# A change to a kernel

A Trainium2 kernel in raw Bass. Each change is traced through the code before it is run; then its result is given, and at the end why.

## The kernel

This version passes the check below. Parts that the changes do not touch are left out, as marked.

~~~python
from contextlib import ExitStack
import concourse.bass as bass
from concourse import mybir
ALU = mybir.AluOpType
ACT = mybir.ActivationFunctionType
AX_X = mybir.AxisListType.X
F32 = mybir.dt.float32
BF16 = mybir.dt.bfloat16
U32 = mybir.dt.uint32
P = 128
D = 128
EPS = 1e-5
TWO_ONES = 1.0 + 0x3F80 / 2.0 ** 23
def wait(eng, sem, value):
    if isinstance(value, int):
        if value > 0:
            eng.wait_ge(sem, value)
    else:
        eng.wait_ge(sem, value)
# ... lines 20 to 43 left out
def attention_phase(nc, ctx, sems, psum, x_in, x_all, w, consts, NB):
    C = x_in.shape[1] // P
    T = x_in.shape[1]
# ... lines 47 to 57 left out
    def sb(name, shape, dt=F32):
        return ctx.enter_context(nc.sbuf_tensor(name, shape, dt))
    def sem(name):
        return ctx.enter_context(nc.semaphore(name))
    q_stack = [sb(f"q_stack{i}", [P, NP, T], BF16) for i in range(2)]
    k_stack = [sb(f"k_stack{i}", [P, NP, T], BF16) for i in range(2)]
    v_pad = [sb(f"v_pad{i}", [P, C, H, 32]) for i in range(2)]
    probs = sb("probs", [P, 2 * 4 * C, T])
    RING = 3
    q_parts = sb("q_parts", [P, 3, T], BF16)
    k_parts = sb("k_parts", [P, 3, T], BF16)
    q_rest = sb("q_rest", [P, T])
    k_rest = sb("k_rest", [P, T])
    neg_max = [sb(f"neg_max{i}", [P, C, 4, 2]) for i in range(2)]
    max_parts = sb("max_parts", [P, C, 2, MROWS, 4], BF16)
    max_rows = sb("max_rows", [MROWS * 8, T], BF16)
# ... lines 74 to 86 left out
    znT = sb("znT", [P, T])
    outT = [sb(f"outT{i}", [P, T]) for i in range(2)]
    rowsum_inv = sb("rowsum_inv", [P, C * 4 * 2])
    o_nat = sb("o_nat", [P, C, 2, 8, HD])
    oT = sb("oT", [P, T])
# ... lines 92 to 101 left out
    yT = sb("yT", [P, T], BF16)
# ... lines 103 to 105 left out
    score_ps = psum[0:2]
    st_ps = psum[2:4]
    acc = psum[4]
    misc = psum[5]
    misc_bf = misc[:, 0:T // 2].bitcast(BF16)
# ... lines 111 to 118 left out
    def live(i, off):
        return not isinstance(i, int) or 0 <= i + off < NB
# ... lines 121 to 128 left out
    def tensor(pe, i, par, extra=None, steps=range(32)):
        def score_max(p, c):
# ... lines 131 to 137 left out
            for h in (1, 0):
                rows = slice(64 * h, 64 * h + KROWS)
                mm = nc.tensor.matmul(score_ps[c % 2][:, h, :], q_stack[bpar][rows, j, c * P:(c + 1) * P],
                                      k_stack[bpar][rows, j, :], start=True, stop=True)
            mm.then_inc(s["max_ps"], 1)
# ... lines 143 to 152 left out
        def prob_v(slot, half):
# ... lines 154 to 165 left out
            cols = slice(half * (T // 2), (half + 1) * (T // 2))
            for g in range(4):
                mm = nc.tensor.matmul(acc[32 * g:32 * g + 32, cols], v_pad[bpar][:, kc, 4 * a + g, :],
# ... lines 169 to 171 left out
            if half == 1:
                mm.then_inc(s["pv_done"], 1)
        def transpose4(src, ident, out, n, done):
            for c in range(C):
                mm = nc.tensor.transpose(out[0:n, c * P:(c + 1) * P], src(c), ident)
            mm.then_inc(done, 1)
# ... lines 178 to 187 left out
        def tokens(n, src, weight, chunks, done):
            for c in chunks:
                mm = nc.tensor.matmul(misc[:, c * D:(c + 1) * D], src[:, c * P:(c + 1) * P], weight[:, :],
                                      start=True, stop=True)
            if C - 1 in chunks:
                mm.then_inc(done, 1)
        def features(n, half):
            cols = slice(half * (T // 2), (half + 1) * (T // 2))
            mm = nc.tensor.matmul(bank_of(n, i)[:, cols], w[n][:, :], znT[:, cols], start=True, stop=True)
            if half == 1:
                mm.then_inc(s[n + "_ps"], 1)
# ... lines 199 to 333 left out
    def vector(dve, i, par, extra=None, steps=range(32)):
        def divide(u, b):
# ... lines 336 to 343 left out
            nc.vector.tensor_tensor(
                o_nat[:, :, u], o[:, :, 0:HD].rearrange("p (c g) d -> p c g d", c=C),
                rowsum_inv[:, :].rearrange("p (c g) -> p c g", c=C).unsqueeze(3).to_broadcast([P, C, 8, HD]),
                ALU.mult).then_inc(s["o_nat_ready"], 1)
        def split_max(half, b):
# ... lines 349 to 354 left out
            nc.vector.tensor_tensor(max_parts[:, :, :, 1], m, max_parts[:, :, :, 0], ALU.subtract)\
                .then_inc(s["max_split"], 1)
        def behind(u):
            q = s["quant_step"]
            b = i - 2
            if u == 0 and live(i, -2):
                wait(dve, q, 9 * b + 5)
                nc.vector.tensor_scalar(y_absmax[:, :], y_absmax[:, :], 464.0, 464.0, ALU.max, ALU.subtract)\
# ... lines 363 to 377 left out
            if u == 10 and live(i, -1):
# ... lines 379 to 381 left out
                nc.vector.tensor_tensor(att[:, :, :].rearrange("p c d -> p (c d)"), misc[:, :],
                                        z_res[:, :, :].rearrange("p c d -> p (c d)"), ALU.add)\
# ... lines 384 to 406 left out
            if u == 26 and live(i, -1):
                wait(dve, q, 9 * b + 2)
                nc.vector.tensor_tensor(y_sum[:, :], y_scaled[:, :], y_grid[:, :], ALU.add).then_inc(q, 1)
            if u == 27 and live(i, 1):
                split_max(0, i + 1)
            if u == 28 and live(i, -1):
                wait(dve, q, 9 * b + 3)
                wait(dve, s["yT_ps"], b)
                nc.vector.tensor_tensor(y_q[:, :, :].rearrange("p c d -> p (c d)"), y_sum[:, :], y_grid[:, :],
                                        ALU.subtract).then_inc(q, 1)
            if u == 30 and live(i, -1):
                nc.vector.tensor_reduce(y_absmax[:, :], y_scaled[:, :].rearrange("p (c d) -> p c d", c=C), AX_X,
# ... lines 419 to 425 left out
        for p in range(NP):
            j, b = (p + LEAD) % NP, (i if p < NP - LEAD else i + 1)
            for c in range(C):
                if C * p + c not in steps:
                    continue
                if live(b, 0):
# ... lines 432 to 434 left out
                    nc.vector.tensor_reduce(neg_max[j // 4][:, c, j % 4, :], score_ps[c % 2][:, :, :], AX_X, ALU.max,
# ... lines 436 to 443 left out
    def per_token(x):
        return x.unsqueeze(2).to_broadcast([P, C, D])
    PARTS = ("z_res", "zn", "x1", "f_b", "y", "split", "x2")
    def pool(gp, i, par, extra=None, parts=PARTS):
        TT, TS = nc.gpsimd.tensor_tensor, nc.gpsimd.tensor_scalar
# ... lines 449 to 453 left out
        def split(n, parts, rest):
            b = i + 2
            wait_apart(gp, s[n + "_hi"], 2 * (b + 1), past_wait)
            TT(rest[:, :], rest[:, :], parts[:, 0, :], ALU.subtract).then_inc(s[n + "_lo"], 1)
# ... lines 458 to 460 left out
            TT(parts[:, 2, :], rest[:, :], parts[:, 1, :], ALU.subtract).then_inc(s[n + "_lo"], 1)
        if "z_res" in parts and live(i, -1):
# ... lines 463 to 465 left out
            TT(z_res[:, :, :], x_of(b), per_token(mean_rs[:, b, 0, :]), ALU.subtract).then_inc(q, 1)
# ... lines 467 to 469 left out
            TT(z_res[:, :, :], z_res[:, :, :], consts["b_proj"][:, :].unsqueeze(1).to_broadcast([P, C, D]),
               ALU.add).then_inc(q, 1)
        if extra:
            extra()
        if "zn" in parts and live(i, 2):
# ... lines 475 to 477 left out
            TS(t(0), mv_a[:, :, 1], EPS, None, ALU.add).then_inc(q, 1)
# ... lines 479 to 486 left out
            TS(t(3), t(2), EPS, None, ALU.add).then_inc(q, 1)
# ... lines 488 to 492 left out
            TT(centred[:, :, :], x_of(b), per_token(mean_rs[:, b, 0, :]), ALU.subtract).then_inc(q, 1)
# ... lines 494 to 496 left out
        if "x1" in parts and live(i, -1):
# ... lines 498 to 500 left out
            TS(t(0), mv_b[:, :, 1], EPS, None, ALU.add).then_inc(q, 1)
# ... lines 502 to 506 left out
            for c in range(C):
                TS(att_c[:, c, :], att[:, c, :], tiny[:, 2, c:c + 1], tiny[:, 1, c:c + 1], ALU.add, ALU.mult)\
                    .then_inc(q, 1)
            wait_apart(gp, q, at0 + 7, past_wait)
            TT(x_of(b), x_of(b), att_c[:, :, :], ALU.add).then_inc(q, 1)
        if "f_b" in parts and live(i, -2):
# ... lines 513 to 515 left out
            TT(f_b[:, :, :], f_bf[:, :, :], consts["ffn_bias"][:, :].unsqueeze(1).to_broadcast([P, C, D]), ALU.add)\
                .then_inc(s["ffn_biased"], 1)
        if "y" in parts and live(i, -1):
# ... lines 519 to 521 left out
            TS(t(0), mv_c[:, :, 1], EPS, None, ALU.add).then_inc(q, 1)
            TT(att_c[:, :, :], x_of(b), per_token(mv_c[:, :, 0]), ALU.subtract).then_inc(q, 1)
# ... lines 524 to 535 left out
        if "x2" in parts and live(i, -2):
# ... lines 537 to 542 left out
            TT(f_c[:, :, :], f_b[:, :, :], per_token(tiny_bf[:, 0, :]), ALU.subtract).then_inc(q, 1)
            TS(tiny_bf[:, 2, :], tiny_bf[:, 1, :], EPS, None, ALU.add).then_inc(q, 1)
# ... lines 545 to 549 left out
            TT(t(7), t(6), poison[:, :], ALU.add).then_inc(q, 1)
# ... lines 551 to 553 left out
            TT(x_of(b), x_of(b), f_c[:, :, :], ALU.add).then_inc(q, 2)
# ... lines 555 to 604 left out
def hawk_moe_phase(nc, ctx, sems, psum, x_all, slots, padded, acc_y, spare, ahead, w, consts, out, NB, T):
    C = T // P
    E = consts["rev"].shape[2]
    CAPACITY = 100
    TAPS = 4
    assert NB * C <= 256
    def sb(name, shape, dt=F32):
        return ctx.enter_context(nc.sbuf_tensor(name, shape, dt))
    two = lambda n: slots[:, n:n + 2, :]
    one = lambda n: slots[:, n, :]
    grown, h, gh = (two(n) for n in (0, 2, 4))
    xn2, t, h4, y, xn2T, h4T = (one(n) for n in range(6, 12))
    conv, gate_g = (two(12), two(14)), (two(16), two(18))
    tan_f, inp, alpha, beta = (two(n) for n in (20, 22, 24, 26))
    zx = (one(28), one(29))
    xn = one(30)
    xT_pad = spare[:, 0:T + TAPS - 1]
    xT = xT_pad[:, TAPS - 1:]
    xc_pad = padded[:, 0:T + TAPS - 1]
    stats = {n: (sb(f"bn_{n}", [P, C, 6]), sb(f"mv_{n}", [P, C, 2])) for n in ("t", "x3", "y")}
    h_sum = sb("h_sum", [P, C])
    EARLY = NB - 2
    bn_x2 = [sb(f"bn_x2_{k}", [P, C, 6]) for k in range(2)]
    mv_x2 = ahead[:, 0:NB * C * 2].rearrange("p (b c s) -> p b c s", b=NB, c=C)
    rs_x2 = ahead[:, NB * C * 2:NB * C * 6].rearrange("p (n b c) -> p n b c", n=4, b=NB)
    rs = {n: sb(f"rs_{n}", [P, 3, C]) for n in ("h", "t", "x3", "y")}
    top = sb("top", [P, 8, C])
    exps = sb("exps", [P, C, E])
    shifted = sb("shifted", [P, C, E])
    ranked = sb("ranked", [P, C, E])
    placed = sb("placed", [P, C, E])
# ... lines 636 to 649 stand in the diff
    def live(i, off):
        return not isinstance(i, int) or 0 <= i + off < NB
    PAIR0 = [("forget", -1, s["tanf_ready"], 2, 2), ("xc", 0, s["conv_init"], 2, 2), ("gate", 0, s["gate_ready"], 1, 1)]
    PAIR1 = [("inp", -1, s["inp_tanh"], 2, 2), ("mg", -2, s["mg_ready"], 1, 1), ("mx", -2, s["grown_ready"], 1, 1)]
    BANK_T = [("xT", 0, s["xT_ready"], 1, 1), ("xn2T", -2, s["xn2T_ready"], 1, 1), ("h4T", -3, s["h4T_ready"], 1, 1)]
    BANK_Y = [("y", -4, s["y_ready"], 1, 1), ("shrink", -3, s["t_ready"], 1, 1)]
    def x2_stats(dve, b):
        wait(dve, sems["x2_step"], 10 * (b + 1))
        raw_stats(nc, bn_x2[b % 2], lambda c: x_all[:, b, c * D:(c + 1) * D], s["stat_x2_raw"], C)
        wait(dve, s["stat_x2_raw"], C * (b + 1))
        for c in range(C):
            nc.vector.bn_aggr(mv_x2[:, b, c, :], bn_x2[b % 2][:, c, :]).then_inc(s["stat_x2"], 1)
    def root_x(gp, b):
        wait_apart(gp, s["stat_x2"], C * (b + 1), past_wait)
        nc.gpsimd.tensor_tensor(rs_x2[:, 2, b, :], mv_x2[:, b, :, 1], consts["pow"][:, 0, :], ALU.pow)\
            .then_inc(s["root_x"], 1)
    def roots_z(gp, b):
        TT, TS = nc.gpsimd.tensor_tensor, nc.gpsimd.tensor_scalar
        q, at = s["rs_x2_step"], 4 * b
        wait_apart(gp, s["stat_x2"], C * (b + 1), past_wait)
        TS(rs_x2[:, 0, b, :], mv_x2[:, b, :, 1], EPS, None, ALU.add).then_inc(q, 1)
        TT(rs_x2[:, 3, b, :], mv_x2[:, b, :, 0], consts["pow"][:, 2, :], ALU.mult).then_inc(q, 1)
        wait_apart(gp, q, at + 2, past_wait)
        TT(rs_x2[:, 1, b, :], rs_x2[:, 0, b, :], consts["pow"][:, 0, :], ALU.pow).then_inc(q, 1)
        wait_apart(gp, q, at + 3, past_wait)
        TT(rs_x2[:, 3, b, :], rs_x2[:, 3, b, :], rs_x2[:, 1, b, :], ALU.mult).then_inc(q, 1)
    def normed_x(gp, b):
        TT = nc.gpsimd.tensor_tensor
        per_token = lambda x: x.unsqueeze(2).to_broadcast([P, C, D])
# ... lines 679 to 681 left out
        TT(rows(xn), rows(x_all[:, b, :]), per_token(mv_x2[:, b, :, 0]), ALU.subtract).then_inc(s["xn_step"], 1)
# ... lines 683 to 687 left out
    def tensor(pe, i, par, between=None, drain=False):
        def transpose4(src, done):
            for c in range(C):
                mm = nc.tensor.transpose(bank_t[:, c * P:(c + 1) * P], src[:, c * P:(c + 1) * P],
                                         consts["ident"][:, :])
            mm.then_inc(done, 1)
        def two_chunks(dst, weight, first, src, done):
            K = len(src)
            for n in range(2):
                for k in range(K):
                    mm = nc.tensor.matmul(dst[:, n, :], weight[:, k, (first + n) * P:(first + n + 1) * P], src[k],
                                          start=(k == 0), stop=(k == K - 1))
            mm.then_inc(done, 1)
        def natural(dst, src, weight, done):
            for c in range(C):
                for k in range(2):
                    mm = nc.tensor.matmul(dst[:, c * D:(c + 1) * D], src[:, k, c * P:(c + 1) * P], weight[:, k, :],
                                          start=(k == 0), stop=(k == 1))
            mm.then_inc(done, 1)
        def forget_or_inp(name, dst, uses, first, b):
            cv = conv[(par + 1) & 1]
            wait(pe, s["conv_init"], 2 * (b + 1))
            wait(pe, s["conv_step"], (TAPS - 1) * (b + 1))
            bank_free(pe, i, live, uses, name)
            two_chunks(dst, w["gates"], first, [cv[:, k, :] for k in range(2)], s[name + "_ps"])
        def routed(i, free=None):
            if live(i, -4):
                b = i - 4
                wait(pe, s["h4T_ready"], b + 1)
                wait(pe, s["top_step"], 2 * b)
# ... lines 718 to 733 stand in the diff
            if live(i, -1):
                forget_or_inp("forget", pair0, PAIR0, 0, i - 1)
        def wout(i):
            if live(i, -2):
                b = i - 2
                wait(pe, s["xh_ready"], b)
                for k in range(2):
                    wait(pe, s["gh_ready"], 2 * b + k + 1)
                    for c in range(C):
                        mm = nc.tensor.matmul(bank_o[:, c * D:(c + 1) * D], gh[:, k, c * P:(c + 1) * P], w["out"][:, k, :],
                                              start=(k == 0 and c == 0), stop=(k == 1), skip_group_check=True)
                mm.then_inc(s["wout_ps"], 1)
        def shrink(i, free=None):
            if live(i, -3):
                b = i - 3
                wait(pe, s["grown_ready"], b + 1)
                if free:
# ... lines 751 to 756 stand in the diff
                wait(pe, s["xn_ready"], i + 1)
                if free:
                    wait(pe, *free)
                else:
                    bank_free(pe, i, live, BANK_T, "xT")
                transpose4(xn, s["xT_ps"])
        def gate_in(i):
            if live(i, -1):
                forget_or_inp("inp", pair1, PAIR1, 2, i - 1)
        def xn2_t(i, free=None):
            if live(i, -2):
                b = i - 2
                wait(pe, s["xn2_ready"], b + 1)
                if free:
                    wait(pe, *free)
                else:
                    bank_free(pe, i, live, BANK_T, "xn2T")
                transpose4(xn2, s["xn2T_ps"])
        def convolved(i, free=None):
            if live(i, 0):
                wait(pe, s["xT_ready"], i + 1)
                if free:
                    wait(pe, *free)
                else:
                    bank_free(pe, i, live, PAIR0, "xc")
                for tap in range(TAPS):
                    nc.tensor.matmul(pair0[:, 0, :], w["in_tap"][:, tap, :], xT_pad[:, tap:tap + T],
                                     start=(tap == 0), stop=(tap == TAPS - 1))
                nc.tensor.matmul(pair0[:, 1, :], w["in"][:, 0, 3 * P:4 * P], xT, start=True, stop=True)\
                    .then_inc(s["xc_ps"], 1)
        def cumulated(i):
            if live(i, -4):
                b = i - 4
                wait(pe, s["route_step"], 5 * b + 3)
                wait(pe, s["count_step"], 2 * b)
                wait(pe, s["place_step"], 3 * b)
# ... lines 793 to 799 stand in the diff
                nc.tensor.matmul(cum_ps, consts["ones"][:, :], counts[:, :].unsqueeze(1).to_broadcast([P, C, E]),
                                 start=False, stop=True, skip_group_check=True).then_inc(s["cum_ready"], 1)
        def grow_gate(i, free=None):
            if live(i, -2):
                b = i - 2
                wait(pe, s["xn2T_ready"], b + 1)
                if free:
                    wait(pe, *free)
                else:
                    bank_free(pe, i, live, PAIR1, "mg")
                two_chunks(pair1, w["grow"], 0, [xn2T], s["mg_ps"])
        def gate(i, free=None):
            if live(i, 0):
                if free:
                    wait(pe, *free)
                else:
                    bank_free(pe, i, live, PAIR0, "gate")
                two_chunks(pair0, w["in"], 0, [xT], s["gate_ps"])
        def h4_t(i, free=None):
            if live(i, -3):
                b = i - 3
                wait(pe, s["h4_ready"], C * (b + 1))
                if free:
                    wait(pe, *free)
                else:
                    bank_free(pe, i, live, BANK_T, "h4T")
                transpose4(h4, s["h4T_ps"])
        def grow_mul(i, free=None):
            if live(i, -2):
                if free:
                    wait(pe, *free)
                else:
                    bank_free(pe, i, live, PAIR1, "mx")
                two_chunks(pair1, w["grow"], 2, [xn2T], s["mx_ps"])
        if drain:
            routed(NB)
            forget(NB)
            cumulated(NB)
            gate_in(NB)
            wout(NB)
            shrink(NB)
            xn2_t(NB)
            wout(NB + 1)
            grow_gate(NB)
            grow_mul(NB)
            xn2_t(NB + 1, (s["xn2T_ready"], NB - 1))
            shrink(NB + 1, (s["t_ready"], NB - 2))
            grow_gate(NB + 1)
            h4_t(NB, (s["xn2T_ready"], NB))
            grow_mul(NB + 1)
            routed(NB + 1, (s["t_ready"], NB - 1))
            shrink(NB + 2, (s["y_ready"], NB - 2))
            cumulated(NB + 1)
            h4_t(NB + 1, (s["h4T_ready"], NB - 2))
            routed(NB + 2, (s["t_ready"], NB))
            h4_t(NB + 2)
            cumulated(NB + 2)
            routed(NB + 3, (s["y_ready"], NB - 1))
            cumulated(NB + 3)
        else:
            routed(i)
            forget(i)
            point(between, i, "forget")
            wout(i)
            shrink(i)
            x_t(i)
            gate_in(i)
            point(between, i, "inp")
            xn2_t(i)
            convolved(i)
            point(between, i, "conv")
            cumulated(i)
            grow_gate(i)
            gate(i)
            point(between, i, "gate")
            h4_t(i)
            grow_mul(i)
    def scalar(act, i, par, between=None, drain=False):
        A = nc.scalar.activation
        def route_exps(i):
            if live(i, -4):
                b = i - 4
                wait(act, s["top_step"], 2 * (b + 1))
                wait(act, s["route_step"], 5 * b)
                A(exps[:, :, :], shifted[:, :, :], ACT.Exp).then_inc(s["exps_ready"], 1)
        def decay(i):
            if live(i, -1):
# ... lines 887 to 889 left out
                for n in range(2):
                    A(tan_f[:, n, :], pair0[:, n, :], ACT.Tanh, bias=consts["b_half"][:, n:n + 1], scale=0.5)\
# ... lines 892 to 914 left out
        def x_t(i):
            if live(i, 0):
                wait(act, s["xT_ps"], i + 1)
                wait(act, s["gate_ps"], i)
                A(xT, bank_t[:, :], ACT.Copy, scale=consts["gamma1"][:, 0:1]).then_inc(s["xT_ready"], 1)
# ... lines 920 to 929 left out
        def gate_in(i):
            if live(i, -1):
                b = i - 1
                wait(act, s["inp_ps"], b + 1)
                for n in range(2):
                    A(inp[:, n, :], pair1[:, n, :], ACT.Tanh, bias=consts["b_half"][:, 2 + n:3 + n], scale=0.5)\
                        .then_inc(s["inp_tanh"], 1)
        def xn2_t(i):
            if live(i, -2):
# ... lines 939 to 941 left out
                A(xn2T, bank_t[:, :], ACT.Copy, scale=consts["gamma2"][:, 0:1]).then_inc(s["xn2T_ready"], 1)
        def convolved(i):
            par = i % 2
            if live(i, 0):
                wait(act, s["xc_ps"], i + 1)
                wait(act, s["conv_step"], (TAPS - 1) * i)
                A(xc_pad[:, TAPS - 1:], pair0[:, 1, :], ACT.Copy).then_inc(s["xc_copied"], 1)
                wait(act, s["inp_ps"], i - 1)
                wait(act, s["u_ready"], i - 1)
                A(conv[par][:, 1, :], pair0[:, 1, :], ACT.Identity, bias=consts["conv_b"][:, 1:2],
                  scale=consts["conv_w"][:, 1, TAPS - 1:TAPS]).then_inc(s["conv_init"], 1)
                A(conv[par][:, 0, :], pair0[:, 0, :], ACT.Identity, bias=consts["conv_b"][:, 0:1])\
                    .then_inc(s["conv_init"], 1)
        def grow_gelu(i):
            if live(i, -2):
# ... lines 957 to 959 left out
                A(grown, pair1[:, :, :], ACT.Gelu).then_inc(s["mg_ready"], 1)
        def h4_t(i):
            if live(i, -3):
                b = i - 3
                wait(act, s["h4T_ps"], b + 1)
                wait(act, s["y_ps"], b)
                A(h4T, bank_t[:, :], ACT.Copy).then_inc(s["h4T_ready"], 1)
        def gate(i):
            par = i % 2
            if live(i, 0):
                wait(act, s["gate_ps"], i + 1)
                wait(act, s["gh_ready"], 2 * (i - 1))
                A(gate_g[par], pair0[:, :, :], ACT.Gelu).then_inc(s["gate_ready"], 1)
# ... lines 973 to 1026 left out
    def vector(dve, i, par, between=None, drain=False):
        TT, TS, STT = nc.vector.tensor_tensor, nc.vector.tensor_scalar, nc.vector.scalar_tensor_tensor
        chunk = lambda x: (lambda c: x[:, c * D:(c + 1) * D])
        x_chunk = lambda b: (lambda c: x_all[:, b, c * D:(c + 1) * D])
        par1 = (par + 1) & 1
        def raw(which, name, src):
            raw_stats(nc, stats[which][0], src, s[f"stat_{name}_raw"], C)
        def aggregate(which, name, b):
            mean_var(nc, dve, *stats[which], s[f"stat_{name}_raw"], s[f"stat_{name}"], C, b, past_wait)
        def scaled(dst, src, mv, r, done):
            for c in range(C):
                TS(dst[:, c * D:(c + 1) * D], src(c), mv[:, c, 0:1], r[:, c:c + 1], ALU.subtract, ALU.mult)\
                    .then_inc(done, 1)
        def taps(which):
            q, at = s["conv_step"], (TAPS - 1) * i
            for tap in which:
                if tap == 0:
                    wait(dve, s["xc_copied"], i + 1)
                    wait(dve, s["conv_init"], 2 * i + 1)
                else:
                    wait(dve, q, at + tap)
                STT(conv[par][:, 1, :], xc_pad[:, tap:tap + T], consts["conv_w"][:, 1, tap:tap + 1],
                    conv[par][:, 1, :], ALU.mult, ALU.add).then_inc(q, 1)
        def routed(i):
            if live(i, -4):
                b = i - 4
                wait(dve, s["y_ps"], b + 1)
                if i > NB + 1:
# ... lines 1055 to 1073 stand in the diff
            wait(dve, s["rs_y_step"], 5 * (b + 1))
            scaled(y, chunk(y), stats["y"][1], rs["y"][:, 2, :], s["yn_part"])
            wait(dve, s["yn_part"], C * (i - NB))
            TT(x_all[:, b, :], x_all[:, b, :], y, ALU.add).then_inc(s["x4_ready"], 1)
        def ranks(i):
            if live(i, -4):
                b = i - 4
                q, at = s["route_step"], 5 * b
                wait(dve, s["top_step"], 2 * (b + 1))
                STT(ranked[:, :, :], shifted[:, :, :], 0.0, consts["rev"][:, :, :], ALU.is_ge, ALU.mult).then_inc(q, 1)
                wait(dve, q, at + 1)
                nc.vector.tensor_reduce(top[:, 1, :], ranked[:, :, :], AX_X, ALU.max).then_inc(q, 1)
                wait(dve, q, at + 2)
                wait(dve, s["cum_ready"], b)
                wait(dve, s["place_step"], 3 * b)
                TT(chosen[:, :, :], consts["rev"][:, :, :], top[:, 1, :].unsqueeze(2).to_broadcast([P, C, E]),
                   ALU.is_equal).then_inc(q, 1)
        def sum_h(i):
            par = i % 2
            if live(i, -2):
                b = i - 2
                wait(dve, s["wout_ps"], b + 1)
                wait(dve, s["z3_ready"], C * (b + 1))
                TT(zx[par], zx[par], bank_o[:, :], ALU.add).then_inc(s["xh_ready"], 1)
        def sum_t(i):
            par1 = (i + 1) % 2
            if live(i, -3):
# ... lines 1101 to 1103 left out
                TT(t, zx[par1], bank_y[:, :], ALU.add).then_inc(s["t_ready"], 1)
# ... lines 1105 to 1112 left out
        def exps_sum(i):
            if live(i, -4):
# ... lines 1115 to 1117 left out
                nc.vector.tensor_reduce(top[:, 2, :], exps[:, :, :], AX_X, ALU.add).then_inc(q, 1)
        def exps_inv(i):
            if live(i, -4):
# ... lines 1121 to 1123 left out
                wait(dve, s["rs_y_step"], 5 * b)
                nc.vector.reciprocal(top[:, 3, :], top[:, 2, :]).then_inc(q, 1)
# ... lines 1126 to 1130 left out
        def counts_of(i):
            if live(i, -4):
# ... lines 1133 to 1135 left out
                nc.vector.tensor_reduce(counted[:, :], chosen[:, :, :].rearrange("p c e -> p e c"), AX_X, ALU.add)\
# ... lines 1137 to 1145 left out
        def gated_in(i):
            par1 = (i + 1) % 2
            if live(i, -1):
# ... lines 1149 to 1151 left out
                STT(inp, inp, 1.0, conv[par1], ALU.add, ALU.mult).then_inc(s["u_ready"], 1)
        def place(i):
            if live(i, -4):
# ... lines 1155 to 1157 left out
                TT(placed[:, :, :], chosen[:, :, :], cum_ps.rearrange("p (c e) -> p c e", e=E), ALU.mult).then_inc(q, 1)
        def place_sum(i):
            if live(i, -4):
# ... lines 1161 to 1163 left out
                nc.vector.tensor_reduce(top[:, 6, :], placed[:, :, :], AX_X, ALU.add).then_inc(q, 1)
                wait(dve, s["count_step"], 2 * b + 1)
                TT(counts[:, :], counts[:, :], counted[:, :], ALU.add).then_inc(s["count_step"], 1)
                wait(dve, q, at + 2)
                wait(dve, s["rs_y_step"], 5 * b)
                STT(top[:, 7, :], top[:, 6, :], float(CAPACITY), top[:, 3, :], ALU.is_le, ALU.mult).then_inc(q, 1)
# ... lines 1170 to 1172 left out
        def norm_x3(i):
            if live(i, -3):
                b = i - 3
                wait(dve, s["rs_x3_step"], 2 * (b + 1))
                wait(dve, s["h4T_ps"], b)
                scaled(h4, x_chunk(b), stats["x3"][1], rs["x3"][:, 1, :], s["h4_ready"])
# ... lines 1179 to 1181 left out
        def scan(i):
            if live(i, -1):
# ... lines 1184 to 1189 left out
                for n in range(2):
                    nc.vector.tensor_tensor_scan(h[:, n, :], alpha[:, n, :], inp[:, n, :], 0.0, ALU.mult, ALU.add)\
                        .then_inc(s["h_ready"], 1)
        def grow_mul(i):
            if live(i, -2):
# ... lines 1195 to 1197 left out
                TT(grown, grown, pair1[:, :, :], ALU.mult).then_inc(s["grown_ready"], 1)
# ... lines 1199 to 1279 left out
    def pool(gp, i, par, between=None, drain=False):
        TT, TS = nc.gpsimd.tensor_tensor, nc.gpsimd.tensor_scalar
        half_neg = consts["pow"][:, 0, :]
        per_token = lambda x: x.unsqueeze(2).to_broadcast([P, C, D])
        rows = lambda x: x.rearrange("p (c d) -> p c d", c=C)
        def rsqrt(name, b):
            q, mv, r = s[f"rs_{name}_step"], stats[name][1], rs[name]
            wait_apart(gp, s[f"stat_{name}"], C * (b + 1), past_wait)
            TS(r[:, 0, :], mv[:, :, 1], EPS, None, ALU.add).then_inc(q, 1)
            wait_apart(gp, q, 2 * b + 1, past_wait)
            TT(r[:, 1, :], r[:, 0, :], half_neg, ALU.pow).then_inc(q, 1)
        def x4(b):
            wait_apart(gp, s["yn_ready"], b + 1, past_wait)
            TT(x_all[:, b, :], x_all[:, b, :], acc_y, ALU.add).then_inc(s["x4_ready"], 1)
# ... lines 1294 to 1317 left out
        def x3_sum(i):
            if live(i, -3):
                b = i - 3
                wait_apart(gp, s["tn_ready"], C * (b + 1), past_wait)
                TT(x_all[:, b, :], x_all[:, b, :], t, ALU.add).then_inc(s["x3_ready"], 1)
# ... lines 1323 to 1328 left out
        def routed_root(i):
            if live(i, -4):
                b = i - 4
                q, at = s["rs_y_step"], 5 * b
                wait_apart(gp, s["route_step"], 5 * (b + 1), past_wait)
                TT(top[:, 4, :], top[:, 3, :], top[:, 3, :], ALU.mult).then_inc(q, 1)
                wait_apart(gp, q, at + 1, past_wait)
                wait_apart(gp, s["stat_y"], C * (b + 1), past_wait)
                TT(top[:, 5, :], top[:, 4, :], stats["y"][1][:, :, 1], ALU.mult).then_inc(q, 1)
                wait_apart(gp, q, at + 2, past_wait)
                TS(rs["y"][:, 0, :], top[:, 5, :], EPS, None, ALU.add).then_inc(q, 1)
# ... lines 1340 to 1344 left out
                TT(rows(acc_y), rows(y), per_token(stats["y"][1][:, :, 0]), ALU.subtract).then_inc(s["yc_ready"], 1)
        def routed_sum(i):
            if live(i, -4):
                b = i - 4
                wait_apart(gp, s["place_step"], 3 * (b + 1), past_wait)
                wait_apart(gp, s["rs_y_step"], 5 * b + 4, past_wait)
                TT(rs["y"][:, 2, :], rs["y"][:, 1, :], top[:, 7, :], ALU.mult).then_inc(s["rs_y_step"], 1)
# ... lines 1352 to 1354 left out
                wait_apart(gp, s["rs_y_step"], 5 * (b + 1), past_wait)
# ... lines 1356 to 1404 left out
    def early_tensor(pe, u):
        if u == 14:
            wait(pe, s["xn_ready"], 1)
            wait(pe, sems["max_read"], 32 * NB)
            for c in range(C):
                mm = nc.tensor.transpose(pair1[:, 0, c * P:(c + 1) * P], xn[:, c * P:(c + 1) * P], consts["ident"][:, :])
            mm.then_inc(s["xT_ps"], 1)
# ... lines 1412 to 1414 left out
        if 17 <= u < 17 + TAPS:
            tap = u - 17
            nc.tensor.matmul(pair0[:, 0, :], w["in_tap"][:, tap, :], xT_pad[:, tap:tap + T],
                             start=(tap == 0), stop=(tap == TAPS - 1))
        if u == 17 + TAPS:
            nc.tensor.matmul(pair0[:, 1, :], w["in"][:, 0, 3 * P:4 * P], xT, start=True, stop=True)\
                .then_inc(s["xc_ps"], 1)
        if u in (27, 28):
# ... lines 1423 to 1425 left out
            mm = nc.tensor.matmul(pair0[:, n, :], w["in"][:, 0, n * P:(n + 1) * P], xT, start=True, stop=True)
            if n == 1:
                mm.then_inc(s["gate_ps"], 1)
    def early_scalar(act, u):
        A = nc.scalar.activation
        if u == 15:
            wait(act, s["xT_ps"], 1)
            A(xT, pair1[:, 0, :], ACT.Copy, scale=consts["gamma1"][:, 0:1]).then_inc(s["xT_ready"], 1)
        if u == 23:
            wait(act, s["xc_ps"], 1)
            A(xc_pad[:, TAPS - 1:], pair0[:, 1, :], ACT.Copy).then_inc(s["xc_copied"], 1)
        if u == 24:
            A(conv[0][:, 1, :], pair0[:, 1, :], ACT.Identity, bias=consts["conv_b"][:, 1:2],
              scale=consts["conv_w"][:, 1, TAPS - 1:TAPS]).then_inc(s["conv_init"], 1)
        if u == 25:
            A(conv[0][:, 0, :], pair0[:, 0, :], ACT.Identity, bias=consts["conv_b"][:, 0:1])\
                .then_inc(s["conv_init"], 1)
        if u == 31:
            wait(act, s["gate_ps"], 1)
            A(gate_g[0], pair0[:, :, :], ACT.Gelu).then_inc(s["gate_ready"], 1)
    def early_vector(dve, u):
# ... lines 1447 to 1450 left out
        if u == 13:
            nc.vector.tensor_tensor(w["in_tap"][:, :, :], w["in_tap"][:, :, :],
                                    w["in"][:, 0:1, 2 * P:3 * P].to_broadcast([P, 4, P]), ALU.mult)\
                .then_inc(s["taps_set"], 1)
        if u == 28:
            for tap in range(TAPS - 1):
# ... lines 1457 to 1461 left out
                nc.vector.scalar_tensor_tensor(conv[0][:, 1, :], xc_pad[:, tap:tap + T], consts["conv_w"][:, 1, tap:tap + 1],
                                               conv[0][:, 1, :], ALU.mult, ALU.add).then_inc(s["conv_step"], 1)
# ... lines 1464 to 1471 left out
    def all_free(eng):
        wait(eng, sems["pv_done"], 16 * NB)
        wait(eng, sems["max_read"], 32 * NB)
        wait(eng, sems["exp_done"], 64 * NB)
        wait(eng, sems["acc_read"], 2 * NB)
    def iterate(eng, step, between=None):
        for i in range(1, NB):
            step(eng, i, i % 2, between)
        step(eng, NB, NB % 2, drain=True)
    def store(sp, stored):
        with sp.Fori(0, NB) as b:
            wait_apart(sp, s["x4_ready"], b + 1, past_wait)
            sp.dma_start(out[b].rearrange("(c p) d -> p c d", p=P),
                         x_all[:, b, :].rearrange("p (c d) -> p c d", c=C)).then_inc(stored, 16)
        sp.wait_ge(stored, 16 * NB)
    return {"tensor": tensor, "scalar": scalar, "vector": vector, "pool": pool, "store": store,
            "first_half": first_half, "all_free": all_free, "iterate": iterate, "early_tensor": early_tensor, "early_scalar": early_scalar, "early_vector": early_vector, "early_pool": early_pool, "ahead_pool": ahead_pool, "roots_z": roots_z,
            "counts": counts, "xc_pad": xc_pad, "xT_pad": xT_pad}
def build(nc, a, out):
    x_in = a["z"]
    NB, T = x_in.shape[0], x_in.shape[1]
    C = T // P
    E = a["w_gate"].shape[1]
    with ExitStack() as ctx:
        def sb(name, shape, dt=F32):
            return ctx.enter_context(nc.sbuf_tensor(name, shape, dt))
# ... lines 1498 to 1510 stand in the diff
                  "s_in": sb("s_in", [P, 1]), "s_k": sb("s_k", [P, 1]), "s_in_inv": sb("s_in_inv", [P, 1]),
                  "s_k_inv": sb("s_k_inv", [P, 1]), "s_both": sb("s_both", [P, 1])}
        consts.update({"tri": sb("tri", [P, P], BF16), "ones": sb("ones", [P, P], BF16), "rev": sb("rev", [P, C, E]),
                       "conv_w": sb("conv_w", [P, 2, 4]), "conv_b": sb("conv_b", [P, 2]), "b_half": sb("b_half", [P, 4]),
                       "k_half": sb("k_half", [P, 2]), "gamma1": sb("gamma1", [P, 1]), "gamma2": sb("gamma2", [P, 1]),
                       "b_expert": sb("b_expert", [P, D]), "tiny": sb("tiny_c", [P, 1])})
        tri_raw = sb("tri_raw", [P, P])
        b_gates = sb("b_gates", [P, 4])
        soft = sb("soft", [P, 8, 2])
        ffn_raw = sb("ffn_raw", [P, D], BF16)
        loaded0, loaded, pool_set, dve_set, dve_const = sem("loaded0"), sem("loaded"), sem("pool_set"), sem("dve_set"), sem("dve_const")
        out_done = sem("out_done")
        sems = {"x_loaded": sem("x_loaded"), "past_wait": sem("past_wait")}
        att = attention_phase(nc, ctx, sems, psum, x_in, x_all, w, consts, NB)
        layer1 = hawk_moe_phase(nc, ctx, sems, psum, x_all, att["probs"],
                                att["v_pad"][0][:, :, :, :].rearrange("p c h e -> p (c h e)"),
                                att["zn"][:, :, :].rearrange("p c d -> p (c d)"),
                                att["q_parts"][:, :, :].rearrange("p a t -> p (a t)").bitcast(F32),
                                att["q_stacks"][0][:, :, :].rearrange("p j t -> p (j t)").bitcast(F32), w, consts, out, NB, T)
        w["in_tap"] = att["probs"][:, 31, :].rearrange("p (k c) -> p k c", c=P)
        soft_step, loaded1, pool_set1, pads_set, pads_set1 = (
            sem("soft_step"), sem("loaded1"), sem("pool_set1"), sem("pads_set"), sem("pads_set1"))
        ffn_scaled, ffn_grid, ffn_under, ffn_over = (att["probs"][:, n, 0:D] for n in range(4))
        loads0 = [(consts[n][:, :], a[n].rearrange("(p a) -> p a", a=1)) for n in ("ln_scale", "ln_bias")]
        loads0 += [(w[n][:, :], a["w_" + n]) for n in ("q", "k")]
        loads = [(ffn_raw[:, :], a["ffn_kernel"])]
        loads += [(w[n][:, :], a["w_" + n]) for n in ("v", "proj")]
        loads += [(consts[n][:, :], a[n].rearrange("(a d) -> a d", a=1).to_broadcast([P, a[n].shape[0]]))
                  for n in ("b_proj", "ffn_bias", "s_in", "s_k")]
# ... lines 1540 to 1546 stand in the diff
                   a["conv_rows"].rearrange("(a d) -> a d", a=1).to_broadcast([P, 4 * P])),
                  (consts["b_expert"][:, :], a["b_expert"].rearrange("(a d) -> a d", a=1).to_broadcast([P, D]))]
        loads1 += [(consts[n][:, :], a[n].rearrange("(p a) -> p a", a=1)) for n in ("gamma1", "gamma2")]
        LOADED1, POOL_SET1 = 16 * len(loads1), 5 + E
        TERMS = 8
        SOFT = 8 + TERMS
        LOADED0, LOADED, POOL_SET, DVE_SET, PADS_SET = 16 * len(loads0), 16 * len(loads), 5, 10, 4
        def set_pads(eng, ops, which, done):
            stack, v = att["k_stacks"][which], att["v_pad"][which]
            ops.memset(stack[:, :, :].rearrange("p j t -> p (j t)").bitcast(F32), TWO_ONES).then_inc(done, 1)
            ops.memset(v[:, :, :, :], 0.0).then_inc(done, 1)
            eng.wait_ge(done, 2)
            dst = v[:, :, :, :].rearrange("p c (u t g) e -> p (c u) t g e", u=2, t=2)
            for t in range(2):
                ops.memset(dst[:, :, t, :, 16 * t + 8:16 * t + 9], 1.0).then_inc(done, 1)
        block = ctx.enter_context(nc.Block())
        @block.sync
        def _(sp):
            att["load_x"](sp, 0)
            for dst, src in loads0:
                sp.dma_start(dst, src).then_inc(loaded0, 16)
            for dst, src in loads:
                sp.dma_start(dst, src).then_inc(loaded, 16)
            sp.wait_ge(pads_set, PADS_SET)
            sp.wait_ge(pads_set1, PADS_SET)
            att["sync"](sp, -2, 0)
# ... lines 1573 to 1581 left out
        def _(gp):
# ... lines 1583 to 1603 left out
            for e in range(E):
                nc.gpsimd.memset(consts["rev"][:, :, e:e + 1], float(E - e)).then_inc(pool_set1, 1)
# ... lines 1606 to 1634 left out
        def _(dve):
# ... lines 1636 to 1650 left out
            TS(ffn_over, ffn_scaled, 464.0, 464.0, ALU.max, ALU.subtract).then_inc(dve_const, 1)
            TS(ffn_under, ffn_scaled, -464.0, 464.0, ALU.min, ALU.add).then_inc(dve_const, 1)
            dve.wait_ge(dve_const, 2)
            nc.vector.tensor_tensor(ffn_over, ffn_over, ffn_under, ALU.subtract)\
# ... lines 1655 to 1662 left out
            nc.vector.tensor_tensor(ffn_scaled, ffn_scaled, ffn_grid, ALU.add).then_inc(dve_set, 1)
            dve.wait_ge(dve_set, 8)
            nc.vector.tensor_tensor(ffn_scaled, ffn_scaled, ffn_grid, ALU.subtract)\
# ... lines 1666 to 1668 left out
            nc.vector.tensor_tensor(w["ffn"][:, :], ffn_scaled, ffn_over, ALU.add).then_inc(dve_set, 1)
# ... lines 1670 to 1672 left out
            def soft_terms():
# ... lines 1674 to 1681 left out
                TS(row(3), row(2), 2.0, None, ALU.add).then_inc(q, 1)
# ... lines 1683 to 1690 left out
                for n in range(TERMS - 2, 0, -1):
                    dve.wait_ge(q, 7 + TERMS - n)
                    nc.vector.scalar_tensor_tensor(row(5), row(5), 1.0 / (2 * n + 1), row(4), ALU.add, ALU.mult)\
                        .then_inc(q, 1)
                dve.wait_ge(q, 7 + TERMS)
                nc.vector.scalar_tensor_tensor(row(5), row(5), 1.0, row(3), ALU.add, ALU.mult).then_inc(q, 1)
                dve.wait_ge(q, SOFT)
                nc.vector.scalar_tensor_tensor(consts["k_half"][:, :], row(5), -8.0, row(6), ALU.mult, ALU.add)\
# ... lines 1699 to 1791 left out
def layouts(i):
    import numpy as np
    D = 128
# ... lines 1795 to 1801 left out
    for n in ("W_in", "W_gates", "W_out", "W_grow", "W_shrink"):
        a[n.lower()] = L1[n].T
    a["conv_w"] = L1["conv_w"].reshape(2, D, 4).transpose(1, 0, 2)
    a["conv_rows"] = L1["conv_w"].reshape(2, D, 4)[0].T.reshape(-1)
    for n in ("conv_b", "b_gates", "forget_base"):
        a[n] = L1[n].reshape(-1, D).T
    a["gamma1"], a["gamma2"] = L1["gamma1"], L1["gamma2"]
    for n in ("w_gate", "w_expert", "b_expert"):
# ... lines 1810 to 1826 left out
~~~

## The check

Each version is built for the chip and then run in the instruction-level simulator with its race detector on. The run must end, and the outputs must be finite and agree with the reference within bounds. A version can fail by a data race, a semaphore race, a deadlock, NaN or inf, wrong values, a read of memory that it has not written, or a refusal by the build. The simulator fills memory that was never written with NaN and refuses most reads of bytes that still belong to an earlier tile.

## Change 1, to the kernel above

~~~diff
--- before.py
+++ after.py
@@ -636,14 +636,17 @@
     chosen = sb("chosen", [P, C, E], BF16)
     counts = sb("counts", [P, E], BF16)
     counted = sb("counted", [P, E])
-    pair0, pair1, bank_t, bank_o, bank_y, bank_r = psum
-    log_ps = bank_r[:, 0:C * E]
-    cum_ps = bank_r[:, 2 * C * E:3 * C * E]
+    pair0, pair1, bank_t, bank_o, bank_y, bank_r, bank_yr = psum
+    both_ps = bank_yr[:, :, 0:2 * (D + E)].rearrange("p n (c m) -> p n c m", c=2)
+    y_ps, log_ps = both_ps[:, :, :, 0:D], both_ps[:, :, :, D:D + E]
+    CUM = 3 * D
+    cum_ps = bank_r[:, CUM:CUM + C * E]
+    by_bank = lambda v: v.rearrange("p (n c) e -> p n c e", n=2)
     names = ("stat_x2_raw stat_x2 root_x rs_x2_step xn_step xn_ready xT_ps xT_ready xc_ps xc_copied conv_init conv_step gate_ps gate_ready "
              "forget_ps tanf_ready alpha_ready sq_ready om_ready beta_ready inp_ps inp_tanh u_ready xs_ready h_ready "
              "gh_ready z3_ready wout_ps xh_ready stat_h rs_h_step xn2_ready xn2T_ps xn2T_ready "
              "mg_ps mg_ready mx_ps grown_ready shrink_ps t_ready stat_t_raw stat_t rs_t_step tn_ready x3_ready "
-             "stat_x3_raw stat_x3 rs_x3_step h4_ready h4T_ps h4T_ready y_ps y_ready stat_y_raw stat_y rs_y_step logits_ps "
+             "stat_x3_raw stat_x3 rs_x3_step h4_ready h4T_ps h4T_ready y_ps y_ready stat_y_raw stat_y rs_y_step "
              "taps_set top_step exps_ready route_step count_step cum_ready place_step yc_ready yn_ready yn_part x4_ready").split()
     s = {n: ctx.enter_context(nc.semaphore("l1_" + n)) for n in names}
     past_wait = sems["past_wait"]
@@ -718,16 +721,12 @@
                 wait(pe, s["place_step"], 3 * b - 2)
                 if b == 0:
                     wait(pe, sems["ffn_read"], NB)
-                for c in range(C):
-                    mm = nc.tensor.matmul(log_ps[:, c * E:(c + 1) * E], h4T[:, c * P:(c + 1) * P], w["route"][:, :],
-                                          start=True, stop=True)
-                mm.then_inc(s["logits_ps"], 1)
                 if free:
                     wait(pe, *free)
                 else:
                     bank_free(pe, i, live, BANK_Y, "y")
                 for c in range(C):
-                    mm = nc.tensor.matmul(bank_y[:, c * D:(c + 1) * D], h4T[:, c * P:(c + 1) * P], w["expert"][:, :],
+                    mm = nc.tensor.matmul(both_ps[:, c // 2, c % 2, :], h4T[:, c * P:(c + 1) * P], w["route_expert"][:, :],
                                           start=True, stop=True)
                 mm.then_inc(s["y_ps"], 1)
         def forget(i):
@@ -751,6 +750,8 @@
                     wait(pe, *free)
                 else:
                     bank_free(pe, i, live, BANK_Y, "shrink")
+                if live(i, -4):
+                    wait(pe, s["top_step"], 2 * (i - 3))
                 natural(bank_y, grown, w["shrink"], s["shrink_ps"])
         def x_t(i, free=None):
             if live(i, 0):
@@ -793,7 +794,7 @@
                 nc.tensor.matmul(cum_ps, consts["tri"][:, :], chosen[:, :, :].rearrange("p c e -> p (c e)"),
                                  start=True, stop=False, skip_group_check=True)
                 for c in range(C - 1):
-                    later = bank_r[:, 2 * C * E + (c + 1) * E:3 * C * E]
+                    later = bank_r[:, CUM + (c + 1) * E:CUM + C * E]
                     nc.tensor.matmul(later, consts["ones"][:, :],
                                      chosen[:, c:c + 1, :].to_broadcast([P, C - 1 - c, E]),
                                      start=False, stop=False, skip_group_check=True)
@@ -1055,19 +1056,19 @@
                     wait(dve, s["x4_ready"], b)
                 else:
                     wait(dve, s["yc_ready"], b)
-                TT(y.rearrange("p (c d) -> p c d", c=C), bank_y[:, :].rearrange("p (c d) -> p c d", c=C),
-                   consts["b_expert"][:, :].unsqueeze(1).to_broadcast([P, C, D]), ALU.add).then_inc(s["y_ready"], 1)
+                TT(y.rearrange("p (n c d) -> p n c d", n=2, c=2), y_ps,
+                   consts["b_expert"][:, :].unsqueeze(1).unsqueeze(1).to_broadcast([P, 2, 2, D]), ALU.add).then_inc(s["y_ready"], 1)
                 q = s["top_step"]
-                wait(dve, s["logits_ps"], b + 1)
-                nc.vector.tensor_reduce(top[:, 0, :], log_ps.rearrange("p (c e) -> p c e", e=E), AX_X, ALU.max)\
+                wait(dve, s["y_ps"], b + 1)
+                nc.vector.tensor_reduce(top[:, 0, :].rearrange("p (n c) -> p n c", n=2), log_ps, AX_X, ALU.max)\
                     .then_inc(q, 1)
                 wait(dve, s["y_ready"], b + 1)
                 raw("y", "y", chunk(y))
                 wait(dve, q, 2 * b + 1)
                 wait(dve, s["route_step"], 5 * b)
                 wait(dve, s["exps_ready"], b)
-                TT(shifted[:, :, :], log_ps.rearrange("p (c e) -> p c e", e=E),
-                   top[:, 0, :].unsqueeze(2).to_broadcast([P, C, E]), ALU.subtract).then_inc(q, 1)
+                TT(by_bank(shifted[:, :, :]), log_ps,
+                   by_bank(top[:, 0, :].unsqueeze(2)).to_broadcast([P, 2, 2, E]), ALU.subtract).then_inc(q, 1)
                 aggregate("y", "y", b)
         def routed_out(i):
             b = i - 4
@@ -1498,13 +1499,15 @@
         def sem(name):
             return ctx.enter_context(nc.semaphore(name))
         psum = [ctx.enter_context(nc.psum_tensor(f"bank_pair{i}", [P, 2, T], F32)) for i in range(2)]
-        psum += [ctx.enter_context(nc.psum_tensor(f"bank{i}", [P, T], F32)) for i in range(4)]
+        psum += [ctx.enter_context(nc.psum_tensor(f"bank{i}", [P, T], F32)) for i in range(2)]
+        bank_yr = ctx.enter_context(nc.psum_tensor("bank_pair2", [P, 2, T], F32))
+        psum += [bank_yr[:, 0, :], bank_yr[:, 1, :], bank_yr]
         x_all = sb("x_all", [P, NB, C * D])
         w = {"q": sb("w_q", [P, P]), "k": sb("w_k", [P, P]), "v": sb("w_v", [P, P]), "proj": sb("w_proj", [P, P]),
              "ffn": sb("w_ffn", [P, P], BF16)}
         w.update({"in": sb("w_in", [P, 1, 4 * P]),  "gates": sb("w_gates", [P, 2, 4 * P]), "out": sb("w_out", [P, 2, P]),
                   "grow": sb("w_grow", [P, 1, 4 * P]), "shrink": sb("w_shrink", [P, 2, P]),
-                  "route": sb("w_route", [P, E]), "expert": sb("w_expert", [P, P])})
+                  "route_expert": sb("w_route_expert", [P, P + E])})
         consts = {"ident": sb("ident", [P, P]), "ident_bf": sb("ident_bf", [P, P], BF16),
                   "pow": sb("pow", [P, 3, C]), "b_proj": sb("b_proj", [P, D]), "ffn_bias": sb("ffn_bias", [P, D], BF16),
                   "ln_scale": sb("ln_scale", [P, 1]), "ln_bias": sb("ln_bias", [P, 1]),
@@ -1540,7 +1543,7 @@
         loads1 = [(w["in"][:, 0, :], a["w_in"]), (w["gates"][:, :, :], a["w_gates"].rearrange("(k p) n -> p k n", p=P)),
                   (w["out"][:, :, :], a["w_out"].rearrange("(k p) n -> p k n", p=P)), (w["grow"][:, 0, :], a["w_grow"]),
                   (w["shrink"][:, :, :], a["w_shrink"].rearrange("(k p) n -> p k n", p=P)),
-                  (w["route"][:, :], a["w_gate"]), (w["expert"][:, :], a["w_expert"]),
+                  (w["route_expert"][:, P:], a["w_gate"]), (w["route_expert"][:, 0:P], a["w_expert"]),
                   (consts["conv_w"][:, :, :], a["conv_w"]), (consts["conv_b"][:, :], a["conv_b"]),
                   (b_gates[:, :], a["b_gates"]), (soft[:, 0, :], a["forget_base"]),
                   (w["in_tap"][:, :, :].rearrange("p k c -> p (k c)"),
~~~

### Trace

1. The hunks in order.
 - Names: `psum` unpacks to seven; `both_ps`, `y_ps`, `log_ps` are views of `bank_yr`; `cum_ps` moves to column 384 of `bank_r`; semaphore `logits_ps` is dropped.
 - PE `routed`: the logits matmuls go; one matmul per chunk writes D+E columns at `both_ps[:, c // 2, c % 2, :]`.
 - PE `shrink`: a new wait on `top_step` for `2 * (i - 3)` when `live(i, -4)`.
 - PE `cumulated`: `later` uses `CUM`.
 - DVE `routed`: bias add, max and subtract use 4-D views; the wait on `logits_ps` becomes one on `y_ps`.
 - `build`: two single banks plus `bank_pair2`, whose halves become `psum[4]` and `psum[5]`.
 - Weights: `route` and `expert` become `route_expert`, [P, P + E], with two loads.

2. PSUM space and indices. `w["in_tap"] = att["probs"][:, 31, :]` and its `(k c)` split with `c=P` into four taps give T = 512 and C = 4, so one [P, T] fp32 row is one 2 KiB bank. The pairs take 4 banks, the singles 2 and `bank_pair2` 2: eight, as before. `acc = psum[4]` and `misc = psum[5]` are now access patterns; their printed uses are slices and a `.bitcast`, which the same file applies to other sliced views. Indices 0 to 5 still mean the same roles. This closes.

3. Do the columns fit? The old `cum_ps` ended at 12E within 512 columns, so E is at most 42. Two chunks need 256 + 2E columns, at most 340, so `both_ps` stays below 384 and does not overlap `cum_ps`. `cum_ps` ends at 384 + 4E, within the bank only for E up to 32; E itself is not printed. Each matmul writes 128 + E columns of one bank, within the one-bank limit. No certain fault here.

4. Are the DVE operands legal? The bias add has out [P, 2, 2, D], one PSUM input and an SBUF broadcast of the same shape. The max reduces [P, 2, 2, E] to [P, 2, 2]. The subtract has one PSUM input and `top` broadcast to [P, 2, 2, E]. Each has at most one PSUM tensor, which the PSUM page of the Trainium skill allows. Reading over two banks already occurs with `pair1[:, :, :]` in `grow_mul`. Closed.

5. Who writes `route_expert`? Two loads: columns P to P+E from `w_gate`, columns 0 to P from `w_expert`. They are disjoint and cover the tile. `len(loads1)` is unchanged, so `LOADED1` agrees with the increments. The column order matches `both_ps`, expert first and logits after. Closed.

6. Can the written bits spoil a sum? The PSUM page of the Trainium skill says a first matmul clears the bits, not the data, over the bank in the quadrants it writes. The expert matmuls for c = 2, 3 clear bits in `bank_r`. The cumulative group in that bank is issued without a `routed` between its matmuls, and matmuls start and complete in program order. Data of y and logits survives the clear made by `tri`. Closed.

7. Bank conflicts in `bank_r`. `routed` for b waits `place_step` at 3b - 2, which is the first step of `place` for b - 1, its read of `cum_ps`. `cumulated` waits `route_step` at 5b + 3; the third step follows `ranks`, which waits `top_step` at 2(b + 1), and the subtract behind that value came after DVE waited `y_ready` at b + 1. So reads of y and logits are finished before the cumulative write. Closed.

8. Bank conflicts in `bank_y`. Chunks 0 and 1 of the logits now live in the bank that `shrink` overwrites. `y_ready` alone would not cover the max and subtract; the added wait is meant for that. In the steady body `routed(i)` precedes `shrink(i)`. For i = 4 (when that is below NB), `routed` handles b = 0 and `shrink` waits `top_step` at 2, both increments of block 0. For a middle i = 6 it waits for 6, the total after block 2, whose matmuls were already issued by `routed(6)`. On DVE the waits between `y_ready` and the subtract are `route_step` 5b and `exps_ready` b, which belong to earlier blocks. No cycle in the steady body.

9. Does the same hold in the drain? Its order on PE is not `routed` then `shrink` for each i:
 `routed(NB)` ... `shrink(NB)` ... `shrink(NB + 1, (s["t_ready"], NB - 2))` ... `routed(NB + 1, (s["t_ready"], NB - 1))`, then `shrink(NB + 2, (s["y_ready"], NB - 2))`, ... `routed(NB + 2, ...)`.
 At `shrink(NB)`: the awaited value is 2(NB - 3), for block NB - 4, issued by `routed(NB)`. Satisfied.
 At `shrink(NB + 1)`: `live(NB + 1, -4)` tests 0 <= NB - 3 < NB, true for NB of at least 3. The wait is `top_step` >= 2(NB + 1 - 3) = 2(NB - 2), meaning block NB - 3 has been reduced and subtracted. With NB = 8, for example: wait for 12, while blocks 0 to 4 give only 10.

10. Can anything earlier supply those two increments? In the printed code `top_step` is counted two per block: `routed` on PE waits 2 * b, `ranks` and `route_exps` wait 2 * (b + 1), and the two increments are the max and the subtract in DVE `routed`. For block NB - 3 DVE first executes `wait(dve, s["y_ps"], b + 1)`, that is NB - 2. The printed increment of `y_ps` is the last expert matmul in PE `routed`, and for block NB - 3 that is `routed(NB + 1)`. It stands after `shrink(NB + 1)` in the same PE program, behind the new wait. PE waits for DVE, DVE waits for PE: a closed cycle on every schedule.

11. Could the drain be skipped or the guard be false? `iterate` ends with `step(eng, NB, NB % 2, drain=True)`, and `live` with an integer evaluates the range. The guard is false only for NB below 3; NB is not printed, but a five-stage pipeline with `EARLY = NB - 2` points to more blocks. `free` does not bypass the wait, since the added `if live(i, -4)` follows the if/else. `shrink(NB + 2)` has the same fault: it wants 2(NB - 1), block NB - 2, ahead of `routed(NB + 2)`.

12. Was the wait even needed there? Before `shrink(NB + 1)` the latest logits in `bank_y` are of block NB - 4, value 2(NB - 3). The added index assumes the steady order, which the drain rearranges.

13. Weighing: layout, operands, loads and the new sharing of `bank_r` close, with only the unseen E open. The drain wait of steps 9 and 10 cannot be met on any schedule, so the forecast is that the run stops in the drain with PE and DVE waiting on each other.

Verdict before the run: it deadlocks (chance of passing: 3 in 100).

### Result

The version deadlocked.

~~~text
DeadlockException: Deadlock detected!
simulate(): machine quiescent with 46 timeline(s) still parked — deadlock:
  core 0 I-12373: parked on SemWait { wait: SyncWait { sync_type: semaphore, id: 209, ant_name: Some("l1_h4T_ps"), wait_mode: sem_ge_imm, wait_value: Some(14), wait_reg: None }, receive_overhead_ns: 4 }
  core 0 I-1262: parked on SemWait { wait: SyncWait { sync_type: semaphore, id: 226, ant_name: Some("l1_x4_ready"), wait_mode: sem_ge_reg, wait_value: None, wait_reg: Some("SP_tmp_1259") }, receive_overhead_ns: 0 }
  core 0 I-20810: parked on SemWait { wait: SyncWait { sync_type: semaphore, id: 217, ant_name: Some("l1_top_step"), wait_mode: sem_ge_imm, wait_value: Some(28), wait_reg: None }, receive_overhead_ns: 29 }
  core 0 I-3406: parked on SemWait { wait: SyncWait { sync_type: semaphore, id: 201, ant_name: Some("l1_stat_t"), wait_mode: sem_ge_imm, wait_value: Some(60), wait_reg: None }, receive_overhead_ns: 35 }
[cut]
~~~

## Trying a fix

Steps 9 to 12 found it. The `l1_top_step` wait at 28 is 2(NB - 2) with NB = 16, in `shrink(NB + 1)`; 14 on `l1_h4T_ps` matches the Scalar wait for `h4_t(NB)`, issued later. Calls with `free` need one block fewer, `shrink(NB + 2)` included.

~~~diff
--- before.py
+++ after.py
@@ -752,5 +752,5 @@
                     bank_free(pe, i, live, BANK_Y, "shrink")
                 if live(i, -4):
-                    wait(pe, s["top_step"], 2 * (i - 3))
+                    wait(pe, s["top_step"], 2 * (i - 4 if free else i - 3))
                 natural(bank_y, grown, w["shrink"], s["shrink_ps"])
         def x_t(i, free=None):
~~~

With 16 blocks `shrink(NB + 1)` waits for 26, supplied by `routed(NB)`, and `shrink(NB + 2)` for 28, supplied by `routed(NB + 1)`. Each is the total of all logits already issued, so `bank_y` stays protected. The steady calls and `shrink(NB)` pass no `free` and keep their value. What remains is the left-out DVE drain order and a second fault in the shared `bank_r`, which the printed waits on `place_step` and `route_step` appear to exclude. Chance of passing: 88 in 100.

The patched version passed the check.

The pass confirms that the closed cycle in the drain was the fault and that none remained after the patch in this check; the patched version was not run on a chip. The patch cures the fault and keeps the whole change. The wait for 26 in `shrink(NB + 1)` repeats what `shrink(NB)` already awaited, so it adds no order. Tying the count to `free` is right for the two printed calls that pass it, and a new call with `free` would need a recount.

## Why change 1 failed

The rule is from the code: a wait can never be met if the work that its producer needs stands behind that wait on the same queue. Before the change the logits lay in `bank_r`, so the waits for `bank_y` in `shrink` did not have to cover the max and the subtract.

A chip would hang too: the hang page of the Trainium skill lists unsatisfiable semaphore waits as a cause. Chip behaviour is not run.

The trace in hindsight. The forecast was right. Steps 9 and 10 decided it, and their general form in NB holds.

Step 7 is false in "the third step follows `ranks`": the third `route_step` increment is the `chosen` write inside `ranks`; the order claimed still holds. Step 8 is false in "the waits between `y_ready` and the subtract are `route_step` 5b and `exps_ready` b": `wait(dve, q, 2 * b + 1)` stands there too, met by the same block's max.

Step 11's second fault, `shrink(NB + 2)` at 30, is gone from the patched version, which waits for 28 there. Step 3's open E is settled by the pass, since the repair leaves those views alone. Step 2 leaned partly on left-out uses of `acc` and `misc`.

To carry over. When a wait indexed by the loop counter is added to a helper that a drain also calls, walk the drain's own call order and check that nothing that the awaited block needs is issued after the wait on the waiting engine.
